# A change to a kernel

A Trainium2 kernel in Tile for eight cores. Each change is traced through the code before it is run; then its result is given, and at the end why.

## The inputs

From the reference program:

~~~python
kernel_name = 'mk_conv_preact_d2_conv_nchw32_4fd965'
def setup_float32(seed: int = 0):
    np.random.seed(seed)
    _w = jnp.asarray
    def _rec_inputs():
        import jax
        import jax.numpy as jnp
        _gk = jax.random.key(0)
        x = -0.00033 + 1 * jax.random.normal(jax.random.fold_in(_gk, 1), (8, 32, 252, 252), jnp.float32)
        return x
    x = _rec_inputs()
    def _L0_conv_setup():
        import jax, jax.numpy as jnp
        import numpy as np
        key = jax.random.key(0)
        k1, k2 = jax.random.split(key)
        x = jax.random.normal(k1, (8, 32, 252, 252), dtype=jnp.float32)
        weight = jax.random.normal(k2, (32, 32, 5, 5), dtype=jnp.float32)
        return {'x': x, 'weight': weight}
    _L0_conv_all = _L0_conv_setup()
    _L0_conv_in = {k: v for k, v in _L0_conv_all.items() if k in ('weight', )}
    del _L0_conv_all
    def _L1_conv_setup():
        import jax, jax.numpy as jnp
        import numpy as np
        key = jax.random.key(0)
        k1, k2 = jax.random.split(key)
        x = jax.random.normal(k1, (8, 32, 252, 252), dtype=jnp.float32)
        weight = jax.random.normal(k2, (32, 32, 5, 5), dtype=jnp.float32)
        return {'x': x, 'weight': weight}
    _L1_conv_all = _L1_conv_setup()
    _L1_conv_in = {k: v for k, v in _L1_conv_all.items() if k in ('weight', )}
    del _L1_conv_all
    return {
        "x": x,
        "L0_conv_weight": _L0_conv_in["weight"],
        "L1_conv_weight": _L1_conv_in["weight"],
    }
def setup_inputs():
    return {k: jnp.asarray(v).astype(jnp.bfloat16) for k, v in setup_float32(0).items()}
~~~

## The kernel

This version passes the check below.

~~~python
import numpy as np
import concourse.bass as bass
import concourse.tile as tile
from concourse import mybir
from concourse.libnrt import (
    PhysicalAddress,
    get_dma_mask_from_physical,
    logical_to_physical_core_id,
)
BF = mybir.dt.bfloat16
F32 = mybir.dt.float32
ALU = mybir.AluOpType
ACTF = mybir.ActivationFunctionType
GROUPS = [list(range(8))]
NIMG, C, H, W = 8, 32, 252, 252
EPS = 1e-5
def input_shard_spec():
    return {}
def _tables():
    selm = np.zeros((8, 128, 2, 4, 16), np.float32)
    for k in range(8):
        own = range(32 * k, min(32 * k + 32, H))
        for layer, off in ((0, -2), (1, -1)):
            for bi, blocks in enumerate(([0], [1, 2, 3, 4, 5, 6], [7], [8])):
                for s in range(4):
                    inside = (32 * k + off + 4 * blocks[0] + s) in own
                    if inside:
                        for c in range(32):
                            selm[k, s * 32 + c, layer, bi, c // 2] = 1.0
    sel2 = np.zeros((128, 16), np.float32)
    for p in range(128):
        sel2[p, (p % 32) // 2] = 1.0 / (2 * H * W)
    eq = np.zeros((2, 2, 128), np.float32)
    eq[0, 0] = 1.0
    eq[1, 1] = 1.0
    ident = np.tile(np.eye(32, dtype=np.float32), (1, 4))
    idm = np.zeros((128, 4, 128), np.float32)
    for o in range(32):
        for r in range(4):
            for s in range(4):
                a = 1.0 if s == r + 1 else 0.0
                b = 1.0 if (s == 0 and r == 3) else 0.0
                for m, v in enumerate((a, (a + b) / 2, (a - b) / 2, b)):
                    idm[s * 32 + o, m, r * 32 + o] = v
    core = np.zeros((8, 128, 2), np.int32)
    core[0, :, 0] = 1
    core[7, :, 1] = 1
    return selm, sel2, eq, ident, idm, core
def kernel(tc, ins, outs):
    nc = tc.nc
    x, w0, w1 = ins["x"], ins["L0_conv_weight"], ins["L1_conv_weight"]
    out = outs[0]
    Pool, SP = mybir.EngineType.Pool, mybir.EngineType.SP
    selm_np, sel2_np, eq_np, ident_np, idm_np, core_np = _tables()
    d_selm = nc.inline_tensor(selm_np.reshape(8, 128, 128))
    d_sel2 = nc.inline_tensor(sel2_np)
    d_eq = nc.inline_tensor(eq_np)
    d_ident = nc.inline_tensor(ident_np)
    d_idm = nc.inline_tensor(idm_np)
    d_core = nc.inline_tensor(core_np)
    from contextlib import ExitStack
    with ExitStack() as es:
        cst = es.enter_context(tc.sbuf_pool(name="cst", bufs=1))
        tp = es.enter_context(tc.sbuf_pool(name="tp", bufs=2))
        vp = es.enter_context(tc.sbuf_pool(name="vp", bufs=2))
        wp = es.enter_context(tc.sbuf_pool(name="wp", bufs=3))
        ep = es.enter_context(tc.sbuf_pool(name="ep", bufs=2))
        op = es.enter_context(tc.sbuf_pool(name="op", bufs=2))
        sp = es.enter_context(tc.sbuf_pool(name="sp", bufs=3))
        rb = es.enter_context(tc.sbuf_pool(name="rb", bufs=2))
        ps = es.enter_context(tc.psum_pool(name="ps", bufs=6))
        ps2 = es.enter_context(tc.psum_pool(name="ps2", bufs=2))
        dr = es.enter_context(tc.tile_pool(name="dr", bufs=3, space=bass.MemoryType.DRAM))
        pid = nc.sync.partition_id()
        e7 = nc.sync.snap(pid // 7)
        e0 = nc.sync.snap((7 - pid) // 7)
        k32 = nc.sync.snap(pid * 32)
        wraw = cst.tile([32, 2, 800], BF, name="wraw")
        nc.scalar.dma_start(out=wraw[:, 0, :], in_=w0[:, :, :, :].rearrange("o i a b -> o (i a b)"))
        ident_f = cst.tile([32, 128], F32, name="ident_f")
        nc.scalar.dma_start(out=ident_f[:], in_=d_ident[:, :])
        selm = cst.tile([128, 2, 4, 16], F32, name="selm")
        nc.sync.dma_start(out=selm[:].rearrange("p a b c -> p (a b c)"), in_=d_selm[bass.ds(pid, 1), :, :].rearrange("o p f -> (o p) f"))
        corem = cst.tile([128, 2], mybir.dt.int32, name="corem")
        nc.sync.dma_start(out=corem[:], in_=d_core[bass.ds(pid, 1), :, :].rearrange("o p f -> (o p) f"))
        nc.scalar.dma_start(out=wraw[:, 1, :], in_=w1[:, :, :, :].rearrange("o i a b -> o (i a b)"))
        idm_f = cst.tile([128, 4, 128], F32, name="idm_f")
        nc.scalar.dma_start(out=idm_f[:], in_=d_idm[:, :, :])
        sel2 = cst.tile([128, 1, 16], F32, name="sel2")
        nc.scalar.dma_start(out=sel2[:, 0, :], in_=d_sel2[:, :])
        eq = cst.tile([2, 2, 128], F32, name="eq")
        nc.scalar.dma_start(out=eq[:], in_=d_eq[:, :, :])
        xt = cst.tile([128, NIMG, 10, 256], BF, name="xt")
        def load_interior(b):
            src = x[b, :, bass.ds(k32 + 2, 24), :].rearrange("c (j q) w -> q c j w", q=4)
            for s in range(4):
                nc.sync.dma_start(out=xt[32 * s : 32 * s + 32, b, 1:7, 1:253], in_=src[s])
        delta0 = {(0, 0): 4, (0, 1): 2}
        delta7 = {(7, 2): -2, (7, 3): -4, (8, 0): -252}
        for s in range(4):
            if s:
                delta7[(8, s)] = -254
            delta7[(9, s)] = -254
        def load_edges(b0, b1):
            for j in (0, 7, 8, 9):
                for s in range(4):
                    row = k32 + (4 * j + s - 2)
                    if (j, s) in delta0:
                        row = row + e0 * delta0[(j, s)]
                    if (j, s) in delta7:
                        row = row + e7 * delta7[(j, s)]
                    row = (row + 504) % 252
                    nc.sync.dma_start(
                        out=xt[32 * s : 32 * s + 32, b0:b1, j, 1:253],
                        in_=x[b0:b1, :, bass.ds(row, 1), :].rearrange("b c o w -> c (b o) w"),
                    )
        load_interior(0)
        load_edges(0, 2)
        load_interior(1)
        load_interior(2)
        load_edges(2, 8)
        for b in range(3, NIMG):
            load_interior(b)
        ident = cst.tile([32, 128], BF, name="ident")
        nc.vector.tensor_copy(ident[:], ident_f[:])
        idm = cst.tile([128, 4, 128], BF, name="idm")
        nc.vector.tensor_copy(idm[:], idm_f[:])
        m16 = cst.tile([128, 2, 252], mybir.dt.uint16, name="m16")
        nc.gpsimd.memset(m16[:], 0)
        for q in range(2):
            nc.vector.tensor_scalar(m16[:, q, :], m16[:, q, :], corem[:, q : q + 1], None, ALU.add)
        wb = cst.tile([128, 2, 4, 640], BF, name="wb")
        nc.gpsimd.memset(wb[:, :, 0, :], 0.0)
        nc.gpsimd.memset(wb[:, :, 3, :], 0.0)
        for l in range(2):
            wv = wraw[:, l, :].rearrange("o (i t) -> o i t", t=25)
            ta = ps.tile([128, 512], F32, name="strm")
            tb = ps.tile([128, 512], F32, name="strm")
            for t in range(25):
                src = wv[:, :, (t % 5) * 5 + t // 5]
                dst = ta[0:32, t * 32 : t * 32 + 32] if t < 15 else tb[0:32, (t - 15) * 32 : (t - 15) * 32 + 32]
                nc.tensor.matmul(dst, lhsT=src, rhs=ident[:, 0:32], start=True, stop=True)
            wt = cst.tile([32, 800], BF, name=f"wt{l}")
            nc.vector.tensor_copy(wt[:, 0:480], ta[0:32, 0:480])
            nc.scalar.copy(wt[:, 480:800], tb[0:32, 0:320])
            tc_ = ps.tile([128, 512], F32, name="strm")
            td = ps.tile([128, 512], F32, name="strm")
            nc.tensor.matmul(tc_[:, 0:480], lhsT=ident[:], rhs=wt[:, 0:480], start=True, stop=True)
            nc.tensor.matmul(td[:, 0:320], lhsT=ident[:], rhs=wt[:, 480:800], start=True, stop=True)
            wl = cst.tile([128, 5, 160], BF, name=f"wl{l}")
            nc.vector.tensor_copy(wl[:, 0:3, :], tc_[:, 0:480].rearrange("p (b f) -> p b f", b=3))
            nc.scalar.copy(wl[:, 3:5, :], td[:, 0:320].rearrange("p (b f) -> p b f", b=2))
            for s in range(4):
                p = slice(32 * s, 32 * s + 32)
                na = (s + 1) * 32
                nb = (4 - s) * 32
                wbA = wb[p, l, 0, :].rearrange("p (b f) -> p b f", b=5)
                wbB = wb[p, l, 3, :].rearrange("p (b f) -> p b f", b=5)
                nc.vector.tensor_copy(wbA[:, :, 0:na], wl[p, :, 160 - na : 160])
                nc.vector.tensor_copy(wbB[:, :, 128 - nb : 128], wl[p, :, 0:nb])
            nc.vector.tensor_tensor(wb[:, l, 1, :], wb[:, l, 0, :], wb[:, l, 3, :], ALU.add)
            nc.vector.tensor_tensor(wb[:, l, 2, :], wb[:, l, 0, :], wb[:, l, 3, :], ALU.subtract)
            nc.vector.tensor_scalar(wb[:, l, 1:3, :], wb[:, l, 1:3, :], 0.5, None, ALU.mult)
        def halo(eng, v):
            eng.tensor_copy(v[:, :, 0:1], v[:, :, 2:3])
            eng.tensor_copy(v[:, :, 253:254], v[:, :, 251:252])
            eng.tensor_copy(v[:, :, 254:255], v[:, :, 250:251])
            eng.tensor_copy(v[:, :, 255:256], v[:, :, 3:4])
        def stats(v, st):
            for bi, (j0, j1) in enumerate(((0, 1), (1, 7), (7, 8), (8, 9))):
                junk = ep.tile([128, 6, 252], BF, name="junk")
                nc.scalar.activation(junk[:, 0 : j1 - j0, :], v[:, j0:j1, 1:253], ACTF.Copy, accum_out=st[:, bi, 0:1])
                junk = ep.tile([128, 6, 252], BF, name="junk")
                nc.scalar.activation(junk[:, 0 : j1 - j0, :], v[:, j0:j1, 1:253], ACTF.Square, accum_out=st[:, bi, 1:2])
        def exchange(sta, la, stb, lb):
            pst = ps2.tile([128, 128], F32, name="pst")
            for q, (st, l) in enumerate(((sta, la), (stb, lb))):
                for bi in range(4):
                    nc.tensor.matmul(pst[0:2, q * 16 : q * 16 + 16], lhsT=st[:, bi, :], rhs=selm[:, l, bi, :], start=(bi == 0), stop=(bi == 3))
            mine = sp.tile([2, 32], F32, name="mine")
            nc.vector.tensor_copy(mine[:], pst[0:2, 0:32])
            every = sp.tile([2, 8, 32], F32, name="every")
            with tc.collective(replica_groups=GROUPS, shared_outs=[every[:]], sems=1, alternate_barrier_sems=True) as cc:
                n = cc.remote_dma_broadcast_einops(every[:], mine[:], remote_sem=cc.sems[0], repeat="R p f -> S p R f")
                cc.wait_inc(cc.sems[0], n, acquire=[every[:]])
            tot = sp.tile([2, 32], F32, name="tot")
            nc.vector.tensor_reduce(tot[:], every[:].rearrange("q r f -> q f r"), mybir.AxisListType.X, ALU.add)
            bc = ps2.tile([128, 128], F32, name="pst")
            for q in range(2):
                nc.tensor.matmul(bc[:, q * 32 : q * 32 + 32], lhsT=eq[:, q, :], rhs=tot[:], start=True, stop=True)
            tmp = sp.tile([128, 4, 16], F32, name="tmp")
            nc.vector.tensor_tensor(tmp[:], bc[:, 0:64].rearrange("p (a g) -> p a g", g=16), sel2[:].broadcast_to([128, 4, 16]), ALU.mult)
            mv = sp.tile([128, 4], F32, name="mv")
            nc.vector.tensor_reduce(mv[:], tmp[:], mybir.AxisListType.X, ALU.add)
            nsq = sp.tile([128, 2], F32, name="nsq")
            nc.vector.scalar_tensor_tensor(nsq[:], mv[:, 0:2], -1.0, mv[:, 0:2], ALU.mult, ALU.mult)
            nc.vector.tensor_tensor(nsq[:], nsq[:], mv[:, 2:4], ALU.add)
            nc.vector.tensor_scalar(nsq[:], nsq[:], 0.0, EPS, ALU.max, ALU.add)
            rs = sp.tile([128, 2], F32, name="rs")
            nc.scalar.activation(nsq[:], nsq[:], ACTF.Sqrt)
            nc.vector.reciprocal(rs[:], nsq[:])
            return [(mv[:, q : q + 1], rs[:, q : q + 1]) for q in range(2)]
        def weights(l, mean, rstd):
            ws = wp.tile([128, 4, 640], BF, name="ws")
            nc.vector.tensor_scalar(ws[:].rearrange("p m f -> p (m f)"), wb[:, l].rearrange("p m f -> p (m f)"), rstd, None, ALU.mult)
            nc.vector.scalar_tensor_tensor(ws[:, :, 384:512], wb[:, l, :, 384:512], rstd, idm[:], ALU.mult, ALU.add)
            hl = sp.tile([128, 2], BF, name="hl")
            nc.vector.tensor_copy(hl[:, 0:1], mean)
            nc.vector.tensor_tensor(hl[:, 1:2], mean, hl[:, 0:1], ALU.subtract)
            bp = ps2.tile([128, 128], F32, name="pst")
            wv = ws[:].rearrange("p m (b f) -> p m b f", b=5)
            for b in range(5):
                nc.tensor.matmul(bp[:, 0:2], lhsT=wv[:, 1, b, :], rhs=hl[:], start=(b == 0), stop=(b == 4))
            bias = sp.tile([128, 3], F32, name="bias")
            hs = sp.tile([128, 1], F32, name="hs")
            nc.vector.tensor_reduce(hs[:], bp[:, 0:2], mybir.AxisListType.X, ALU.add)
            nc.vector.scalar_tensor_tensor(bias[:, 0:1], hs[:], -2.0, mean, ALU.mult, ALU.add)
            nc.vector.tensor_scalar(bias[:, 1:2], bias[:, 0:1], -1.0, None, ALU.mult)
            nc.vector.tensor_scalar(bias[:, 2:3], bias[:, 0:1], 2.0, None, ALU.mult)
            return wv, bias
        def products(wv, t, mats, t0, nt):
            res = {}
            for m in mats:
                strm = ps.tile([128, 512], F32, name="strm")
                for b in range(5):
                    nc.tensor.matmul(
                        strm[:, 0 : nt * 252],
                        lhsT=wv[:, m, b, :],
                        rhs=t[:, m, t0 : t0 + nt, 4 - b : 256 - b],
                        start=(b == 0),
                        stop=(b == 4),
                    )
                res[m] = strm[:, 0 : nt * 252].rearrange("p (t w) -> p t w", t=nt)
            return res
        def evac3(res, bias, nt, dst):
            c2 = ep.tile([128, 2, 252], F32, name="c2")
            e = ep.tile([128, 2, 252], F32, name="e")
            nc.scalar.activation(c2[:, 0:nt], res[2], ACTF.Identity, bias=bias[:, 1:2])
            nc.vector.scalar_tensor_tensor(e[:, 0:nt], c2[:, 0:nt], bias[:, 2:3], res[1], ALU.add, ALU.add)
            nc.vector.tensor_tensor(dst(1), res[1], c2[:, 0:nt], ALU.subtract)
            nc.vector.tensor_tensor(dst(0), res[0], e[:, 0:nt], ALU.add)
            nc.vector.tensor_tensor(dst(2), res[3], e[:, 0:nt], ALU.add)
        def layer0(b, mean, rstd):
            wv, bias = weights(0, mean, rstd)
            v = xt[:, b]
            t = tp.tile([128, 4, 3, 256], BF, name="t")
            va = v[:, 0:9, :].rearrange("p (t i) w -> p i t w", i=3)
            v0, v1, v2 = va[:, 0], va[:, 1], va[:, 2]
            v3 = v[:, 1:10, :].rearrange("p (t i) w -> p i t w", i=3)[:, 2]
            nc.gpsimd.tensor_tensor(t[:, 1], v1, v2, ALU.add)
            nc.gpsimd.tensor_tensor(t[:, 2], v2, v1, ALU.subtract)
            nc.gpsimd.tensor_tensor(t[:, 0], v0, v2, ALU.subtract)
            nc.gpsimd.tensor_tensor(t[:, 3], v3, v1, ALU.subtract)
            y = vp.tile([128, 9, 256], BF, name="y")
            yv = y[:].rearrange("p (t i) w -> p i t w", i=3)
            for t0, nt in ((0, 2), (2, 1)):
                res = products(wv, t, (2, 1, 0, 3), t0, nt)
                evac3(res, bias, nt, lambda i: yv[:, i, t0 : t0 + nt, 1:253])
            nc.vector.copy_predicated(y[0:32, 0, 1:253], m16[64:96, 0, :], y[64:96, 0, 1:253])
            nc.vector.copy_predicated(y[32:64, 7, 1:253], m16[96:128, 1, :], y[96:128, 6, 1:253])
            nc.vector.copy_predicated(y[64:96, 7, 1:253], m16[64:96, 1, :], y[64:96, 6, 1:253])
            nc.vector.copy_predicated(y[96:128, 7, 1:253], m16[32:64, 1, :], y[32:64, 8, 1:253])
            halo(nc.vector, y)
            return y
        def layer1(b, v, mean, rstd):
            wv, bias = weights(1, mean, rstd)
            t = tp.tile([128, 4, 3, 256], BF, name="t")
            va = v[:, 0:6, :].rearrange("p (t i) w -> p i t w", i=3)
            v0, v1, v2 = va[:, 0], va[:, 1], va[:, 2]
            v3 = v[:, 1:7, :].rearrange("p (t i) w -> p i t w", i=3)[:, 2]
            nc.vector.tensor_tensor(t[:, 2, 0:2], v2, v1, ALU.subtract)
            nc.vector.tensor_tensor(t[:, 1, 0:2], v1, v2, ALU.add)
            nc.vector.tensor_tensor(t[:, 0, 0:2], v0, v2, ALU.subtract)
            nc.vector.tensor_tensor(t[:, 3, 0:2], v3, v1, ALU.subtract)
            nc.vector.tensor_tensor(t[:, 1, 2], v[:, 7], v[:, 7], ALU.add)
            nc.vector.tensor_tensor(t[:, 0, 2], v[:, 6], v[:, 7], ALU.subtract)
            nc.vector.tensor_tensor(t[:, 3, 2], v[:, 8], v[:, 7], ALU.subtract)
            o = op.tile([128, 8, 252], BF, name="o")
            ov = o[:, 0:6, :].rearrange("p (t i) w -> p i t w", i=3)
            res = products(wv, t, (2, 1, 0, 3), 0, 2)
            evac3(res, bias, 2, lambda i: ov[:, i])
            res = products(wv, t, (1, 0, 3), 2, 1)
            c1 = ep.tile([128, 2, 252], F32, name="c2")
            nc.scalar.activation(c1[:, 0:1], res[1], ACTF.Identity, bias=bias[:, 0:1])
            nc.vector.tensor_tensor(o[:, 6:7], res[0], c1[:, 0:1], ALU.add)
            nc.vector.tensor_tensor(o[:, 7:8], res[3], c1[:, 0:1], ALU.add)
            return o
        def gather(img, o):
            st = dr.tile([128, 2016], BF, name="st")
            sv = st[:].rearrange("(c q) f -> c (q f)", q=4).rearrange("c (g r w) -> r c g w", r=4, w=252)
            for r in range(4):
                nc.sync.dma_start(out=sv[r], in_=o[r * 32 : r * 32 + 32])
            recv = rb.tile([128, 8, 2016], BF, name="recv")
            with tc.collective(replica_groups=GROUPS, shared_outs=[recv[:]], sems=1, alternate_barrier_sems=True) as cc:
                for arm in tc.SwitchCoreId([Pool, SP], n=128):
                    me = arm.logical % 8
                    base = arm.logical - me
                    def ph(r):
                        return logical_to_physical_core_id(base + r, 0, trn_type="TRN2")
                    if me != 0:
                        t = PhysicalAddress.from_phys(ph(0))
                        mask = get_dma_mask_from_physical(arm.pa.phys, ph(0))
                        cc.remote_dma(recv[:, me, :], st[:], remote_sem=cc.sems[0], pid=t.pnc, routing_id=t.rid, dma_engine_mask=mask)
                    else:
                        cc.wait_entry_barrier(synchronizes=[recv[:]])
                        tot = sum(bin(get_dma_mask_from_physical(ph(s), ph(0))).count("1") for s in range(1, 8))
                        cc.wait_inc(cc.sems[0], tot, acquire=[recv[:]])
                        for r in range(4):
                            nc.sync.dma_start(out=out[img, :, 0:32, :].rearrange("c (g r) w -> r c g w", r=4)[r], in_=o[r * 32 : r * 32 + 32])
                        for k in range(1, 7):
                            nc.sync.dma_start(out=out[img, :, 32 * k : 32 * k + 32, :].rearrange("c (q h) w -> c q (h w)", q=4), in_=recv[:, k, :])
                        last = out[img, :, 224:252, :].rearrange("c h w -> c (h w)")
                        rv = recv[:, 7, :].rearrange("(c q) f -> q c f", q=4)
                        for q in range(4):
                            n = 2016 if q < 3 else 1008
                            nc.sync.dma_start(out=last[:, 2016 * q : 2016 * q + n], in_=rv[q, :, 0:n])
        xst = {}
        def xstats(b):
            halo(nc.gpsimd, xt[:, b])
            xst[b] = sp.tile([128, 4, 2], F32, name="xst")
            stats(xt[:, b], xst[b])
        xstats(0)
        xstats(1)
        gn0, gn1, ys = {}, {}, {}
        gn0[0], gn0[1] = exchange(xst[0], 0, xst[1], 0)
        def do0(b):
            ys[b] = layer0(b, *gn0[b])
            yst = sp.tile([128, 4, 2], F32, name="yst")
            stats(ys[b], yst)
            if b + 2 < NIMG:
                xstats(b + 2)
                gn1[b], gn0[b + 2] = exchange(yst, 1, xst[b + 2], 0)
            else:
                gn1[b], _ = exchange(yst, 1, yst, 1)
        def do1(b):
            gather(b, layer1(b, ys[b], *gn1[b]))
        do0(0)
        do0(1)
        for b in range(NIMG):
            do1(b)
            if b + 2 < NIMG:
                do0(b + 2)
~~~

## The check

Each version is built for the chip and then run in the instruction-level simulator with its race detector on. The run must end, and the outputs must be finite and agree with the reference within bounds. A version can fail by a data race, a semaphore race, a deadlock, NaN or inf, wrong values, a read of memory that it has not written, or a refusal by the build. The simulator fills memory that was never written with NaN and refuses most reads of bytes that still belong to an earlier tile. Tile gives a tile its slot at its first write; tiles of one tag take their slots in the order in which the code first writes them, while other ready work may be reordered; a deadlock over slots is found when the kernel is built.

## Change 1, to the kernel above

~~~diff
--- before.py
+++ after.py
@@ -14,19 +14,19 @@
 GROUPS = [list(range(8))]
 NIMG, C, H, W = 8, 32, 252, 252
 EPS = 1e-5
+TAPS = (0, 1, 2, 4, 3)
 def input_shard_spec():
     return {}
 def _tables():
-    selm = np.zeros((8, 128, 2, 4, 16), np.float32)
+    selm = np.zeros((8, 128, 2, 3, 16), np.float32)
     for k in range(8):
-        own = range(32 * k, min(32 * k + 32, H))
         for layer, off in ((0, -2), (1, -1)):
-            for bi, blocks in enumerate(([0], [1, 2, 3, 4, 5, 6], [7], [8])):
-                for s in range(4):
-                    inside = (32 * k + off + 4 * blocks[0] + s) in own
-                    if inside:
-                        for c in range(32):
-                            selm[k, s * 32 + c, layer, bi, c // 2] = 1.0
+            for s in range(4):
+                for c in range(32):
+                    p = s * 32 + c
+                    selm[k, p, layer, 0, c // 2] = 1.0
+                    selm[k, p, layer, 1, c // 2] = -1.0 if 32 * k + off + s < 0 else 0.0
+                    selm[k, p, layer, 2, c // 2] = 1.0 if 32 * k + off + 28 + s < H else 0.0
     sel2 = np.zeros((128, 16), np.float32)
     for p in range(128):
         sel2[p, (p % 32) // 2] = 1.0 / (2 * H * W)
@@ -52,7 +52,7 @@
     out = outs[0]
     Pool, SP = mybir.EngineType.Pool, mybir.EngineType.SP
     selm_np, sel2_np, eq_np, ident_np, idm_np, core_np = _tables()
-    d_selm = nc.inline_tensor(selm_np.reshape(8, 128, 128))
+    d_selm = nc.inline_tensor(selm_np.reshape(8, 128, 96))
     d_sel2 = nc.inline_tensor(sel2_np)
     d_eq = nc.inline_tensor(eq_np)
     d_ident = nc.inline_tensor(ident_np)
@@ -79,7 +79,7 @@
         nc.scalar.dma_start(out=wraw[:, 0, :], in_=w0[:, :, :, :].rearrange("o i a b -> o (i a b)"))
         ident_f = cst.tile([32, 128], F32, name="ident_f")
         nc.scalar.dma_start(out=ident_f[:], in_=d_ident[:, :])
-        selm = cst.tile([128, 2, 4, 16], F32, name="selm")
+        selm = cst.tile([128, 2, 3, 16], F32, name="selm")
         nc.sync.dma_start(out=selm[:].rearrange("p a b c -> p (a b c)"), in_=d_selm[bass.ds(pid, 1), :, :].rearrange("o p f -> (o p) f"))
         corem = cst.tile([128, 2], mybir.dt.int32, name="corem")
         nc.sync.dma_start(out=corem[:], in_=d_core[bass.ds(pid, 1), :, :].rearrange("o p f -> (o p) f"))
@@ -91,10 +91,10 @@
         eq = cst.tile([2, 2, 128], F32, name="eq")
         nc.scalar.dma_start(out=eq[:], in_=d_eq[:, :, :])
         xt = cst.tile([128, NIMG, 10, 256], BF, name="xt")
-        def load_interior(b):
+        def load_interior(b, eng=None):
             src = x[b, :, bass.ds(k32 + 2, 24), :].rearrange("c (j q) w -> q c j w", q=4)
             for s in range(4):
-                nc.sync.dma_start(out=xt[32 * s : 32 * s + 32, b, 1:7, 1:253], in_=src[s])
+                (eng or nc.sync).dma_start(out=xt[32 * s : 32 * s + 32, b, 1:7, 1:253], in_=src[s])
         delta0 = {(0, 0): 4, (0, 1): 2}
         delta7 = {(7, 2): -2, (7, 3): -4, (8, 0): -252}
         for s in range(4):
@@ -125,7 +125,7 @@
         nc.vector.tensor_copy(ident[:], ident_f[:])
         idm = cst.tile([128, 4, 128], BF, name="idm")
         nc.vector.tensor_copy(idm[:], idm_f[:])
-        m16 = cst.tile([128, 2, 252], mybir.dt.uint16, name="m16")
+        m16 = cst.tile([128, 2, 128], mybir.dt.int32, name="m16")
         nc.gpsimd.memset(m16[:], 0)
         for q in range(2):
             nc.vector.tensor_scalar(m16[:, q, :], m16[:, q, :], corem[:, q : q + 1], None, ALU.add)
@@ -137,7 +137,7 @@
             ta = ps.tile([128, 512], F32, name="strm")
             tb = ps.tile([128, 512], F32, name="strm")
             for t in range(25):
-                src = wv[:, :, (t % 5) * 5 + t // 5]
+                src = wv[:, :, (t % 5) * 5 + TAPS[t // 5]]
                 dst = ta[0:32, t * 32 : t * 32 + 32] if t < 15 else tb[0:32, (t - 15) * 32 : (t - 15) * 32 + 32]
                 nc.tensor.matmul(dst, lhsT=src, rhs=ident[:, 0:32], start=True, stop=True)
             wt = cst.tile([32, 800], BF, name=f"wt{l}")
@@ -167,16 +167,18 @@
             eng.tensor_copy(v[:, :, 254:255], v[:, :, 250:251])
             eng.tensor_copy(v[:, :, 255:256], v[:, :, 3:4])
         def stats(v, st):
-            for bi, (j0, j1) in enumerate(((0, 1), (1, 7), (7, 8), (8, 9))):
-                junk = ep.tile([128, 6, 252], BF, name="junk")
-                nc.scalar.activation(junk[:, 0 : j1 - j0, :], v[:, j0:j1, 1:253], ACTF.Copy, accum_out=st[:, bi, 0:1])
-                junk = ep.tile([128, 6, 252], BF, name="junk")
-                nc.scalar.activation(junk[:, 0 : j1 - j0, :], v[:, j0:j1, 1:253], ACTF.Square, accum_out=st[:, bi, 1:2])
-        def exchange(sta, la, stb, lb):
+            for bi, (j0, j1) in enumerate(((0, 7), (0, 1), (7, 8))):
+                n = j1 - j0
+                junk = ep.tile([128, 7, 252], BF, name="junk")
+                nc.scalar.activation(junk[:, 0:n, :], v[:, j0:j1, 1:253], ACTF.Square, accum_out=st[:, bi, 1:2])
+                junk2 = ep.tile([128, 7, 252], BF, name="junk2")
+                nc.vector.tensor_scalar(junk2[:, 0:n, :], v[:, j0:j1, 1:253], 1.0, 0.0, ALU.mult, ALU.add, accum_out=st[:, bi, 0:1])
+        def exchange(*sts):
             pst = ps2.tile([128, 128], F32, name="pst")
-            for q, (st, l) in enumerate(((sta, la), (stb, lb))):
-                for bi in range(4):
-                    nc.tensor.matmul(pst[0:2, q * 16 : q * 16 + 16], lhsT=st[:, bi, :], rhs=selm[:, l, bi, :], start=(bi == 0), stop=(bi == 3))
+            for q in range(2):
+                st, l = sts[min(q, len(sts) - 1)]
+                for bi in range(3):
+                    nc.tensor.matmul(pst[0:2, q * 16 : q * 16 + 16], lhsT=st[:, bi, :], rhs=selm[:, l, bi, :], start=(bi == 0), stop=(bi == 2))
             mine = sp.tile([2, 32], F32, name="mine")
             nc.vector.tensor_copy(mine[:], pst[0:2, 0:32])
             every = sp.tile([2, 8, 32], F32, name="every")
@@ -202,8 +204,9 @@
             return [(mv[:, q : q + 1], rs[:, q : q + 1]) for q in range(2)]
         def weights(l, mean, rstd):
             ws = wp.tile([128, 4, 640], BF, name="ws")
-            nc.vector.tensor_scalar(ws[:].rearrange("p m f -> p (m f)"), wb[:, l].rearrange("p m f -> p (m f)"), rstd, None, ALU.mult)
-            nc.vector.scalar_tensor_tensor(ws[:, :, 384:512], wb[:, l, :, 384:512], rstd, idm[:], ALU.mult, ALU.add)
+            nc.vector.tensor_scalar(ws[:, :, 512:640], wb[:, l, :, 512:640], rstd, None, ALU.mult)
+            nc.vector.tensor_scalar(ws[:, :, 0:512], wb[:, l, :, 0:512], rstd, None, ALU.mult)
+            nc.gpsimd.tensor_tensor(ws[:, :, 512:640], ws[:, :, 512:640], idm[:], ALU.add)
             hl = sp.tile([128, 2], BF, name="hl")
             nc.vector.tensor_copy(hl[:, 0:1], mean)
             nc.vector.tensor_tensor(hl[:, 1:2], mean, hl[:, 0:1], ALU.subtract)
@@ -226,7 +229,7 @@
                     nc.tensor.matmul(
                         strm[:, 0 : nt * 252],
                         lhsT=wv[:, m, b, :],
-                        rhs=t[:, m, t0 : t0 + nt, 4 - b : 256 - b],
+                        rhs=t[:, m, t0 : t0 + nt, 4 - TAPS[b] : 256 - TAPS[b]],
                         start=(b == 0),
                         stop=(b == 4),
                     )
@@ -256,10 +259,11 @@
             for t0, nt in ((0, 2), (2, 1)):
                 res = products(wv, t, (2, 1, 0, 3), t0, nt)
                 evac3(res, bias, nt, lambda i: yv[:, i, t0 : t0 + nt, 1:253])
-            nc.vector.copy_predicated(y[0:32, 0, 1:253], m16[64:96, 0, :], y[64:96, 0, 1:253])
-            nc.vector.copy_predicated(y[32:64, 7, 1:253], m16[96:128, 1, :], y[96:128, 6, 1:253])
-            nc.vector.copy_predicated(y[64:96, 7, 1:253], m16[64:96, 1, :], y[64:96, 6, 1:253])
-            nc.vector.copy_predicated(y[96:128, 7, 1:253], m16[32:64, 1, :], y[32:64, 8, 1:253])
+            yi = y[:].rearrange("p a b -> p (a b)").bitcast(mybir.dt.int32).rearrange("p (a b) -> p a b", a=9)
+            nc.vector.copy_predicated(yi[0:32, 0], m16[64:96, 0, :], yi[64:96, 0])
+            nc.vector.copy_predicated(yi[32:64, 7], m16[96:128, 1, :], yi[96:128, 6])
+            nc.vector.copy_predicated(yi[64:96, 7], m16[64:96, 1, :], yi[64:96, 6])
+            nc.vector.copy_predicated(yi[96:128, 7], m16[32:64, 1, :], yi[32:64, 8])
             halo(nc.vector, y)
             return y
         def layer1(b, v, mean, rstd):
@@ -288,8 +292,6 @@
         def gather(img, o):
             st = dr.tile([128, 2016], BF, name="st")
             sv = st[:].rearrange("(c q) f -> c (q f)", q=4).rearrange("c (g r w) -> r c g w", r=4, w=252)
-            for r in range(4):
-                nc.sync.dma_start(out=sv[r], in_=o[r * 32 : r * 32 + 32])
             recv = rb.tile([128, 8, 2016], BF, name="recv")
             with tc.collective(replica_groups=GROUPS, shared_outs=[recv[:]], sems=1, alternate_barrier_sems=True) as cc:
                 for arm in tc.SwitchCoreId([Pool, SP], n=128):
@@ -298,15 +300,17 @@
                     def ph(r):
                         return logical_to_physical_core_id(base + r, 0, trn_type="TRN2")
                     if me != 0:
+                        for r in range(4):
+                            nc.sync.dma_start(out=sv[r], in_=o[r * 32 : r * 32 + 32])
                         t = PhysicalAddress.from_phys(ph(0))
                         mask = get_dma_mask_from_physical(arm.pa.phys, ph(0))
                         cc.remote_dma(recv[:, me, :], st[:], remote_sem=cc.sems[0], pid=t.pnc, routing_id=t.rid, dma_engine_mask=mask)
                     else:
+                        for r in range(4):
+                            nc.sync.dma_start(out=out[img, :, 0:32, :].rearrange("c (g r) w -> r c g w", r=4)[r], in_=o[r * 32 : r * 32 + 32])
                         cc.wait_entry_barrier(synchronizes=[recv[:]])
                         tot = sum(bin(get_dma_mask_from_physical(ph(s), ph(0))).count("1") for s in range(1, 8))
                         cc.wait_inc(cc.sems[0], tot, acquire=[recv[:]])
-                        for r in range(4):
-                            nc.sync.dma_start(out=out[img, :, 0:32, :].rearrange("c (g r) w -> r c g w", r=4)[r], in_=o[r * 32 : r * 32 + 32])
                         for k in range(1, 7):
                             nc.sync.dma_start(out=out[img, :, 32 * k : 32 * k + 32, :].rearrange("c (q h) w -> c q (h w)", q=4), in_=recv[:, k, :])
                         last = out[img, :, 224:252, :].rearrange("c h w -> c (h w)")
@@ -317,21 +321,24 @@
         xst = {}
         def xstats(b):
             halo(nc.gpsimd, xt[:, b])
-            xst[b] = sp.tile([128, 4, 2], F32, name="xst")
+            xst[b] = sp.tile([128, 3, 2], F32, name="xst")
             stats(xt[:, b], xst[b])
+        gn0, gn1, ys = {}, {}, {}
         xstats(0)
+        (gn0[0],) = exchange((xst[0], 0))[:1]
         xstats(1)
-        gn0, gn1, ys = {}, {}, {}
-        gn0[0], gn0[1] = exchange(xst[0], 0, xst[1], 0)
+        (gn0[1],) = exchange((xst[1], 0))[:1]
         def do0(b):
+            more = b + 2 < NIMG
+            if more:
+                xstats(b + 2)
             ys[b] = layer0(b, *gn0[b])
-            yst = sp.tile([128, 4, 2], F32, name="yst")
+            yst = sp.tile([128, 3, 2], F32, name="yst")
             stats(ys[b], yst)
-            if b + 2 < NIMG:
-                xstats(b + 2)
-                gn1[b], gn0[b + 2] = exchange(yst, 1, xst[b + 2], 0)
-            else:
-                gn1[b], _ = exchange(yst, 1, yst, 1)
+            got = exchange((yst, 1), *([(xst[b + 2], 0)] if more else []))
+            gn1[b] = got[0]
+            if more:
+                gn0[b + 2] = got[1]
         def do1(b):
             gather(b, layer1(b, ys[b], *gn1[b]))
         do0(0)
~~~

### Trace

1. The hunks in order.
 - `TAPS = (0, 1, 2, 4, 3)` is new. `selm` goes from 4 to 3 slots per layer, with -1 entries.
 - `d_selm` is reshaped to (8, 128, 96), and `selm` becomes [128,2,3,16].
 - `load_interior` gains `eng=None`.
 - `m16` becomes int32 [128,2,128].
 - `src` in the weight setup and `rhs` in `products` go through `TAPS`.
 - `stats` uses ranges (0,7), (0,1), (7,8), with the sum on the vector engine and a new tag `junk2`.
 - `exchange(*sts)` runs three matmuls per group.
 - `weights` scales in two parts and adds `idm` on gpsimd at 512:640.
 - The four `copy_predicated` calls work on an int32 view `yi`.
 - `gather` moves the `st` stores and the core-0 output stores inside the arms.
 - The driver issues two opening exchanges and moves `xstats(b + 2)` ahead of `layer0`.

2. Does the `selm` table still count every row once? For layer 0, range (0,7) covers rows 32k-2 to 32k+25, and block 7 covers 32k+26 to 32k+29. Rows 32k+30 and 32k+31 are counted by core k+1 as its block 0, s=0,1. On core 0, rows -2 and -1 are added, then subtracted by slot 1. On core 7, block 7 starts at 250, so s=0,1 count. For layer 1, core k covers 32k-1 to 32k+30, core 0 subtracts row -1, and core 7 counts only 251 in block 7. Each row is counted once. The flat size is 2*3*16 = 96, which matches the DMA.

3. Is the tap order consistent? Position 3 now holds tap 4, read at columns 0:252. Position 4 holds tap 3, read at 1:253. The unshifted tap is the one with start 1, so the identity belongs at 512:640, where the new gpsimd add puts it. The bias matmul sums all five positions in any order. The rest of `ws`, 0:512, is written by the second `tensor_scalar`. gpsimd touches only SBUF here. Rounding to bf16 before the add costs about one extra rounding. This closes on the indices.

4. Is the new statistic legal? `tensor_scalar(... 1.0, 0.0, ALU.mult, ALU.add, accum_out=st[:, bi, 0:1])` accumulates into F32 `st`. ScalarE writes column 1 and VectorE column 0 for bi = 0, 1, 2, so all six values per partition exist before the matmul reads them. `pst[0:2, 0:32]` gets two groups in one bank. The second group's start clears bits, but the first is complete by then and its data stays, as the Trainium skill's PSUM page describes.

5. Does SBUF still hold? Per partition: cst about 67168 B, tp 12288, vp 9216, wp 15360, ep 7056 + 7056 + 4032 + 4032 = 22176, op 8064, rb 64512, sp about 5376. That is 204160 B, against about 208 KiB in the SBUF page of the Trainium skill. It fits by about 8,700 B.

6. Do the `sp` slots lock up? Exchanges E0 and E1 are the opening ones, E2 comes from `do0(0)`, E3 from `do0(1)`. E3's `mv` takes E0's slot, last read by `layer0(0)`, earlier in order. E4 (`do0(2)`) takes E1's, last read by `layer0(1)`. E5 takes E2's, whose readers `do1(0)` and `layer0(2)` come earlier. `xst[3]` takes the slot of `xst[0]`, which E0 has read. No cycle.

7. Does `gather` read `st` unwritten? In arms with `me != 0` the four stores precede `cc.remote_dma(... st[:] ...)` on the same tile, so the dependency is tracked. Arm 0 never reads `st`; it writes rows 0:32 from `o` and then waits. The wait count `tot` is unchanged.

8. What does `yi` read? `y` is [128, 9, 256] bf16, so each row becomes 128 int32 words; `a=9` gives 9*128 = 1152 words, and the mask has 128 columns, so shapes match. Word 0 covers columns 0 and 1. Word 126 covers 252 and 253. Word 127 covers 254 and 255. The old calls took `1:253`, and the new ones take all 256 columns.

9. Who has written columns 0, 253, 254 and 255 of `y` by then? `evac3` writes `yv[:, i, t0 : t0 + nt, 1:253]`, for t0=0, nt=2 and then t0=2, nt=1, giving rows 0 to 8, columns 1 to 252 only. The remaining four columns are written by `halo(nc.vector, y)`, which stands after the four `copy_predicated` calls. On the same tile the write after the read is kept in that order, so `halo` cannot come first.

10. Could the masks or the later overwrite excuse it? `halo` rewrites those columns in every row, so no bad value would reach the products or the output. The read itself remains: the source operand `yi[64:96, 0]` spans words 0, 126 and 127 on every core, since a mask changes what is stored and not which access pattern the instruction names.

11. Trips: in `do0(0)` and `do0(1)` the two `vp` slots are fresh, so those bytes were never written and hold fill, read as int32. In `do0(2)` the third `y` takes the slot of `ys[0]`. Its columns 0 and 253 to 255 still carry the halo bytes of `ys[0]`, since the new tile has written only 1:253. The source read then touches bytes of an earlier tile, which the check refuses. The last trip, `do0(7)`, would repeat it.

12. Forecast. The tap reorder, the statistics table, the slots and the arms close. The one fault is the widened predicated copy, which reads four columns per row before `halo` writes them. It is present on every schedule, at the latest with the third `y`. Finite output values do not remove it, so the expected end is a refused read of unwritten or stale bytes.

Verdict before the run: it reads memory that it has not written, or goes out of bounds (chance of passing: 14 in 100).

### Result

The version read memory that it had not written, or went out of bounds.

~~~text
concourse.bass_interp.WorkerFailure: Worker process crashed during simulation: 1 (exit code 1), 2 (exit code 1), 3 (exit code 1), 4 (exit code 1), 5 (exit code 1), 6 (exit code 1), 7 (exit code 1), 8 (exit code 1)
Worker 1 raised RuntimeError: Attempt to read data for sbuf tensor y_458 (id: 62) accessed memory that's partially uninitialized
(The other workers' errors are in this exception's `raised`, and on stderr.)
~~~

## Trying a fix

Steps 8 and 9 found it: the message's tensor y_458 fits the tile `y`, whose rows hold columns 1 to 252 when `yi[64:96, 0]` reads words 0 to 127. Columns 0, 253, 254 and 255 must be written first, so `halo(nc.vector, y)` has to precede the predicated copies.

~~~diff
--- before.py
+++ after.py
@@ -260,4 +260,5 @@
                 res = products(wv, t, (2, 1, 0, 3), t0, nt)
                 evac3(res, bias, nt, lambda i: yv[:, i, t0 : t0 + nt, 1:253])
+            halo(nc.vector, y)
             yi = y[:].rearrange("p a b -> p (a b)").bitcast(mybir.dt.int32).rearrange("p (a b) -> p a b", a=9)
             nc.vector.copy_predicated(yi[0:32, 0], m16[64:96, 0, :], yi[64:96, 0])
@@ -265,5 +266,4 @@
             nc.vector.copy_predicated(yi[64:96, 7], m16[64:96, 1, :], yi[64:96, 6])
             nc.vector.copy_predicated(yi[96:128, 7], m16[32:64, 1, :], yi[32:64, 8])
-            halo(nc.vector, y)
             return y
         def layer1(b, v, mean, rstd):
~~~

After `evac3` and `halo`, all 256 columns of the nine rows are written. Each predicated copy moves a whole row, halo columns included, so a replaced row still has the right edges, and no copy's source is an earlier copy's destination. No space or slot is added. The remaining risk is int32 data passing through the vector engine inexactly, or a race in the moved `gather` stores that the crash hid. Chance of passing: 80 in 100.

The patched version passed the check.

The pass confirms that writing the four border columns before the packed reads ends the refusal. The int32 path of the copies and the moved `gather` stores passed with it, not on a chip. The patch cures the fault, adds no order beyond that and gives up nothing of the change. "has to precede" is too strong: a `memset` of `y` ahead of `evac3` would also write those columns, with one more instruction.

## Why change 1 failed

The check as stated fails a version for a read of memory that it has not written, and a predicated copy's read of SBUF bytes that were never written is refused, whatever its mask selects and whatever overwrites them later. Before the change the operands were column slices such as `y[64:96, 0, 1:253]`, which lie wholly inside what `evac3` writes, so `halo(nc.vector, y)` could stand last.

By the code a chip would not be harmed by this fault (not run). If the predicated copy moves each int32 word unchanged, which is assumed here, the copies move unwritten bytes only into columns 0 and 253 to 255, and the later `halo` rebuilds those from interior columns in every row. Only the checker objects.

The trace in hindsight. The forecast was right. Steps 8 and 9 decided it, and both hold. Recounted, the 96 table columns and the four unwritten columns per row stand. Step 5 is slightly low: it rounds the small tiles up to 32 B but not the 3528 B of `junk` and `junk2`; rounded alike, the total is 204256 B with about 8,600 B spare, and it still fits. Step 1 is wrong on one detail: the core-0 output stores already stood inside their arm and only moved ahead of `cc.wait_entry_barrier`. The result settles the question of step 10: neither the mask nor the later `halo` excuses the read. Of the two endings left open in steps 11 and 12, the message reports uninitialized bytes rather than an earlier tile's. That already arises with a first `y`, so the third is not needed. The patched version passed, so the failing version hid no second fault that this check finds.

To carry over. When a copy is widened from a column slice to whole packed words, list which columns of the tile are written at that point, and check that every column the words cover is written before the read, even if a later instruction overwrites it.
